# A change to a kernel

A Trainium2 kernel in Tile for eight cores. Each change is traced through the code before it is run; then its result is given, and at the end why.

## The inputs

From the reference program:

~~~python
kernel_name = 'mk_recurrent_d1_jaxref_r8_341a5f'
_drawn_inputs = setup_float32
def setup_float32(seed: int=0):
    np.random.seed(seed)
    _w = jnp.asarray
    def _L0_attn_setup():
        import jax, jax.numpy as jnp
        import numpy as np
        import math
        B, S, DM = (1, 256, 512)
        H, HKV, HD = (32, 8, 128)
        EPS = 1e-06
        NEG_INF = -1e+30
        def _alibi_slopes(n_heads: int) -> np.ndarray:
            start = 2 ** (-2 ** (-(math.log2(n_heads) - 3)))
            return np.array([start * start ** i for i in range(n_heads)], dtype=np.float32)
        def _rmsnorm(t, w):
            tf = t.astype(jnp.float32)
            inv = jax.lax.rsqrt(jnp.mean(tf * tf, axis=-1, keepdims=True) + EPS)
            return (tf * inv * w).astype(t.dtype)
        key = jax.random.key(0)
        ks = jax.random.split(key, 5)
        std = 0.02
        return {'x': jax.random.normal(ks[0], (B, S, DM), dtype=jnp.float32), 'Wq': jax.random.normal(ks[1], (H * HD, DM), dtype=jnp.float32) * std, 'Wk': jax.random.normal(ks[2], (HKV * HD, DM), dtype=jnp.float32) * std, 'Wv': jax.random.normal(ks[3], (HKV * HD, DM), dtype=jnp.float32) * std, 'Wo': jax.random.normal(ks[4], (H * HD, DM), dtype=jnp.float32).T * (std / math.sqrt(2 * 32)), 'q_norm_w': jnp.ones((HD,), dtype=jnp.float32), 'k_norm_w': jnp.ones((HD,), dtype=jnp.float32)}
    _L0_attn_in = _L0_attn_setup()
    def _L0_ffn_setup():
        import jax, jax.numpy as jnp
        import numpy as np
        B, S, H, I = (4, 256, 512, 1376)
        key = jax.random.key(0)
        k0, k1, k2, k3 = jax.random.split(key, 4)
        scale = 0.02
        return {'x': jax.random.normal(k0, (B, S, H), dtype=jnp.float32), 'w_gate': jax.random.normal(k1, (I, H), dtype=jnp.float32) * scale, 'w_up': jax.random.normal(k2, (I, H), dtype=jnp.float32) * scale, 'w_down': jax.random.normal(k3, (H, I), dtype=jnp.float32) * scale}
    _L0_ffn_in = _L0_ffn_setup()
    _d = {'L0_attn_x': _L0_attn_in['x'], 'L0_attn_Wq': _L0_attn_in['Wq'], 'L0_attn_Wk': _L0_attn_in['Wk'], 'L0_attn_Wv': _L0_attn_in['Wv'], 'L0_attn_Wo': _L0_attn_in['Wo'], 'L0_attn_q_norm_w': _L0_attn_in['q_norm_w'], 'L0_attn_k_norm_w': _L0_attn_in['k_norm_w'], 'L0_ffn_w_gate': _L0_ffn_in['w_gate'], 'L0_ffn_w_up': _L0_ffn_in['w_up'], 'L0_ffn_w_down': _L0_ffn_in['w_down']}
    _x0 = _d['L0_attn_x']
    _d['L0_attn_x'] = jax.random.normal(jax.random.fold_in(jax.random.key(0), 1), (2, 1024, 512), dtype=_x0.dtype)
    del _x0
    return _d
def setup_float32(seed=0):
    import zlib
    import numpy as np
    out = dict(_drawn_inputs(seed))
    spreads = {'L0_attn_q_norm_w': (1.0, 0.6), 'L0_attn_k_norm_w': (1.0, 0.6)}
    factors = {'L0_attn_Wq': 8.0,
     'L0_attn_Wk': 8.0,
     'L0_attn_Wv': 8.0,
     'L0_attn_Wo': 8.0,
     'L0_ffn_w_gate': 8.0,
     'L0_ffn_w_up': 8.0,
     'L0_ffn_w_down': 8.0}
    for name, (base, spread) in spreads.items():
        noise = np.random.default_rng([zlib.crc32(name.encode()), seed]).standard_normal(out[name].shape)
        drawn = base * np.exp(spread * noise) if base else spread * noise
        out[name] = jnp.asarray(drawn.astype(out[name].dtype))
    for name, factor in factors.items():
        out[name] = (out[name] * factor).astype(out[name].dtype)
    return out
def setup_inputs():
    return {k: jnp.asarray(v).astype(jnp.bfloat16) for k, v in setup_float32(0).items()}
~~~

## The kernel

This version passes the check below.

~~~python
import math
from contextlib import ExitStack
import numpy as np
import concourse.bass as bass
from concourse import mybir
from concourse.kernels.custom_comms.mesh import tile_mesh_allgather_device, tile_mesh_einops_device
F = mybir.ActivationFunctionType
A = mybir.AluOpType
X8 = ("core_a", "core_b", "hbm")
G8 = [list(range(8))]
SHIFT = 32.0
FULL = 16.0
S, DM, H, HKV, HD, I = 1024, 512, 32, 8, 128, 1376
AC = [(0, 0, 4), (0, 4, 4), (1, 4, 4), (1, 0, 4)]
CH = [(0, 0, 0, 4, 0), (1, 0, 4, 4, 64), (2, 1, 4, 4, 64), (3, 1, 0, 2, 0), (3, 1, 2, 2, 32)]
def input_shard_spec():
    return {
        "L0_attn_Wq": (X8, None),
        "L0_attn_Wk": (X8, None),
        "L0_attn_Wv": (X8, None),
        "L0_attn_Wo": (None, X8),
    }
def _slopes():
    start = 2 ** (-(2 ** (-(math.log2(H) - 3))))
    s = np.array([start * start**i for i in range(H)], dtype=np.float32)
    return np.ascontiguousarray(s.reshape(8, 4)).astype(np.float32)
def kernel(tc, ins, outs):
    nc = tc.nc
    bf, f32, i32 = mybir.dt.bfloat16, mybir.dt.float32, mybir.dt.int32
    x, out = ins["L0_attn_x"], outs[0]
    pid = nc.gpsimd.partition_id()
    slopes_d = nc.inline_tensor(_slopes())
    with (
        tc.sbuf_pool(name="const", bufs=1) as cp,
        tc.sbuf_pool(name="work", bufs=2) as wp,
        tc.psum_pool(name="ps", bufs=2) as ps,
        tc.manual_schedule(engines={mybir.EngineType.SP, mybir.EngineType.Pool}),
        ExitStack() as early,
    ):
        xf = x.rearrange("b s d -> (b s) d")
        of = out.rearrange("b s d -> (b s) d")
        ep = early.enter_context(tc.sbuf_pool(name="early", bufs=1))
        wqkv = ep.tile([128, 4, 768], bf, name="wqkv")
        xT = [ep.tile([128, 4, 1024], bf, name=f"xT{b}") for b in range(2)]
        xt = ep.tile([128, 8, 512], bf, name="xt")
        xo2 = cp.tile([128, 2, 512], bf, name="xo2")
        slo = cp.tile([128, 4], f32, name="slo")
        qkn = cp.tile([128, 2], bf, name="qkn")
        def load_xT(b, half):
            nc.sync.dma_start_transpose(out=xT[b][:, :, half * 512 : half * 512 + 512], in_=x[b][half * 512 : half * 512 + 512, :])
        nc.sync.dma_start_transpose(out=wqkv[:, :, 0:512], in_=ins["L0_attn_Wq"][:, :])
        nc.sync.dma_start_transpose(out=wqkv[:, :, 512:640], in_=ins["L0_attn_Wk"][:, :])
        nc.sync.dma_start_transpose(out=wqkv[:, :, 640:768], in_=ins["L0_attn_Wv"][:, :])
        load_xT(0, 0)
        xv = xf.rearrange("(t p) d -> p t d", p=128)
        nc.sync.dma_start(out=xt[:, 0:4], in_=xv[:, 0:4])
        load_xT(0, 1)
        nc.sync.dma_start(out=xt[:, 4:8], in_=xv[:, 4:8])
        load_xT(1, 0)
        nc.scalar.dma_start(out=qkn[:, 0:1], in_=ins["L0_attn_q_norm_w"].rearrange("(p o) -> p o", o=1))
        nc.scalar.dma_start(out=qkn[:, 1:2], in_=ins["L0_attn_k_norm_w"].rearrange("(p o) -> p o", o=1))
        slo1 = cp.tile([1, 4], f32, name="slo1")
        nc.gpsimd.dma_start(out=slo1[:], in_=slopes_d[bass.ds(pid, 1), :])
        cpl = cp.tile([128, 1], f32, name="cpl")
        nc.vector.memset(cpl[:], SHIFT)
        ones = cp.tile([128, 128], bf, name="ones")
        nc.vector.memset(ones[:], 1.0 / 512)
        u = ep.tile([128, 1024], f32, name="u")
        nc.gpsimd.iota(u[:], pattern=[[-1, 1024]], base=0, channel_multiplier=1, allow_small_or_imprecise_dtypes=True)
        nc.gpsimd.affine_select(out=u[:], in_=u[:], pattern=[[1, 1024]], compare_op=A.is_ge, fill=-1e30, base=0, channel_multiplier=-1)
        idn = cp.tile([128, 128], bf, name="idn")
        nc.gpsimd.memset(idn[:], 0.0)
        nc.gpsimd.affine_select(out=idn[:], in_=idn[:], pattern=[[-1, 128]], compare_op=A.not_equal, fill=1.0, base=0, channel_multiplier=1)
        sel = cp.tile([128, 240], bf, name="sel")
        nc.vector.memset(sel[:], 0.0)
        vx = [cp.tile([128, 8, 129], bf, name=f"vx{b}") for b in range(2)]
        for b in range(2):
            nc.gpsimd.memset(vx[b][:, :, 128:129], 1.0)
        qkw = cp.tile([128, 1], f32, name="qkw")
        nc.vector.tensor_tensor(out=qkw[:], in0=qkn[:, 0:1], in1=qkn[:, 1:2], op=A.mult)
        onef = cp.tile([1, 128], f32, name="onef")
        nc.vector.memset(onef[:], 1.0)
        wc = ep.tile([128, 4, 768], bf, name="wc")
        wm = ep.tile([128, 768], bf, name="wm")
        psl = ps.tile([128, 4], f32, name="psl", tag="o")
        def means():
            nc.tensor.matmul(psl[:], lhsT=onef[:], rhs=slo1[:], start=True, stop=True)
            nc.vector.tensor_copy(slo[:], psl[:])
            for c0, c1 in ((0, 512), (512, 768)):
                pm = ps.tile([128, 512], f32, name="pm", tag="m")
                for k in range(4):
                    nc.tensor.matmul(pm[:, 0 : c1 - c0], lhsT=ones[:], rhs=wqkv[:, k, c0:c1], start=k == 0, stop=k == 3)
                nc.vector.tensor_copy(wm[:, c0:c1], pm[:, 0 : c1 - c0])
                for k in range(4):
                    nc.vector.tensor_tensor(out=wc[:, k, c0:c1], in0=wqkv[:, k, c0:c1], in1=wm[:, c0:c1], op=A.subtract)
        def selector():
            with nc.allow_low_precision("a sum of one 1 and seven 0"):
                nc.vector.reduce_sum(out=sel[:, 112:128], in_=idn[:].rearrange("p (r t) -> p t r", t=16), axis=mybir.AxisListType.X)
            nc.vector.tensor_scalar(out=sel[:, 112:128], in0=sel[:, 112:128], scalar1=0.25, scalar2=None, op0=A.mult)
        dec = cp.tile([128, 4, 1024], bf, name="dec")
        def decays():
            for h in range(4):
                nc.scalar.activation(dec[:, h, :], u[:], F.Exp, scale=slo[:, h : h + 1], bias=cpl[:])
        def rsqrt(dst, src, shp, nm):
            y = wp.tile(shp, f32, name=f"y{nm}", bufs=2)
            t = wp.tile(shp, f32, name=f"t{nm}", bufs=2)
            nc.vector.tensor_scalar(out=y[:].bitcast(i32), in0=src.bitcast(i32), scalar1=-0.5, scalar2=float(0x5F3759DF), op0=A.mult, op1=A.add)
            for it in range(3):
                o = dst if it == 2 else y[:]
                nc.vector.tensor_tensor(out=t[:], in0=y[:], in1=y[:], op=A.mult)
                nc.vector.scalar_tensor_tensor(out=t[:], in0=t[:], scalar=-0.5, in1=src, op0=A.mult, op1=A.mult)
                nc.vector.scalar_tensor_tensor(out=o, in0=t[:], scalar=1.5, in1=y[:], op0=A.add, op1=A.mult)
        mv = cp.tile([128, 16, 2], f32, name="mv")
        ve = cp.tile([128, 16], f32, name="ve")
        rv = cp.tile([128, 16], f32, name="rv")
        def sums(t0, between=None):
            st = wp.tile([128, 2, 6], f32, name="st")
            for i in range(2):
                nc.vector.bn_stats(out=st[:, i], in_=xt[:, (t0 + i) % 8, :])
                if between and i == 0:
                    between()
            return st
        def variances(t0, st):
            for i in range(2):
                nc.vector.bn_aggr(out=mv[:, t0 + i], in_=st[:, i])
            nc.vector.tensor_scalar(out=ve[:, t0 : t0 + 2].unsqueeze(2), in0=mv[:, t0 : t0 + 2, 1:2], scalar1=1e-5, scalar2=None, op0=A.add)
        def rstd(t0):
            nc.scalar.sqrt(rv[:, t0 : t0 + 2], ve[:, t0 : t0 + 2])
            nc.vector.reciprocal(rv[:, t0 : t0 + 2], rv[:, t0 : t0 + 2])
        qkT = [cp.tile([128, 8, 5, 128], bf, name=f"qkT{b}") for b in range(2)]
        kT = [cp.tile([128, 1024], bf, name=f"kT{b}") for b in range(2)]
        def qkv_units(b, t0):
            st = {}
            T = b * 8 + t0
            def mm(i):
                def q():
                    if i == 0:
                        st["ssq"] = wp.tile([128, 2, 5], f32, name="ssq", bufs=3)
                        st["p2"] = ps.tile([128, 2, 256], f32, name="p2", tag="mo"[T // 2 % 2])
                    p1 = ps.tile([128, 512], f32, name="p1", tag="s", bufs=4)
                    st[i] = p1
                    for k in range(4):
                        nc.tensor.matmul(p1[:], lhsT=xT[b][:, k, (t0 + i) * 128 : (t0 + i + 1) * 128], rhs=wc[:, k, 0:512], start=k == 0, stop=k == 3)
                    squares(i, range(4))
                def kv():
                    for k in range(4):
                        nc.tensor.matmul(st["p2"][:, i, :], lhsT=xT[b][:, k, (t0 + i) * 128 : (t0 + i + 1) * 128], rhs=wc[:, k, 512:768], start=k == 0, stop=k == 3)
                    if i == 1:
                        squares(0, (4,))
                        squares(1, (4,))
                return [q, kv]
            def squares(i, js):
                for j in js:
                    junk = ep.tile([128, 128], bf, name="junk", bufs=2)
                    src = st[i][:, j * 128 : (j + 1) * 128] if j < 4 else st["p2"][:, i, 0:128]
                    nc.scalar.activation(junk[:], src, F.Square, accum_out=st["ssq"][:, i, j : j + 1])
            def vcopy():
                for i in range(2):
                    nc.scalar.mul(vx[b][:, t0 + i, 0:128], st["p2"][:, i, 128:256], rv[:, T + i : T + i + 1])
            def norm1():
                st["z"] = z = wp.tile([128, 2, 5], f32, name="z", bufs=2)
                nc.vector.scalar_tensor_tensor(out=z[:], in0=st["ssq"][:], scalar=1e6 / 128, in1=ve[:, T : T + 2].unsqueeze(2).to_broadcast([128, 2, 5]), op0=A.mult, op1=A.add)
            def norm2():
                z = st["z"]
                ri = wp.tile([128, 2, 5], f32, name="ri", bufs=2)
                nc.scalar.activation(z[:], z[:], F.Sqrt, scale=1e-6)
                nc.vector.reciprocal(ri[:], z[:])
                qk = ep.tile([128, 2, 5, 128], bf, name="qk", bufs=2)
                nc.vector.tensor_tensor(out=qk[:, :, 4], in0=st["p2"][:, :, 0:128], in1=ri[:, :, 4:5].to_broadcast([128, 2, 128]), op=A.mult)
                for i in range(2):
                    nc.vector.tensor_tensor(
                        out=qk[:, i, 0:4],
                        in0=st[i][:].rearrange("p (h d) -> p h d", h=4),
                        in1=ri[:, i, 0:4].unsqueeze(2).to_broadcast([128, 4, 128]),
                        op=A.mult,
                    )
                nc.sync.dma_start_transpose(out=qkT[b][:, t0 : t0 + 2].rearrange("p t h d -> p (t h) d"), in_=qk[:].rearrange("p t h d -> p (t h d)"))
                after_pair(b, t0)
            (qa, ka), (qb, kb) = mm(0), mm(1)
            return qa, qb, ka, kb, vcopy, norm1, norm2
        def scale_k(b, t0, n):
            nc.vector.tensor_scalar(out=kT[b][:, t0 * 128 : (t0 + n) * 128].rearrange("p (t d) -> p t d", t=n), in0=qkT[b][:, t0 : t0 + n, 4, :], scalar1=qkw[:], scalar2=None, op0=A.mult)
        okt = cp.tile([128, 64], f32, name="okt")
        def flag_into(dst):
            ri = rinv[:].rearrange("p b h q -> p (b h q)")
            t = wp.tile([128, 64], f32, name="okl", bufs=1)
            nc.vector.tensor_scalar(out=t[:], in0=ri, scalar1=math.exp(16.0 - SHIFT), scalar2=None, op0=A.is_le)
            nc.vector.scalar_tensor_tensor(out=okt[:], in0=ri, scalar=1e-37, in1=t[:], op0=A.is_ge, op1=A.mult)
            cnt = wp.tile([128, 1], bf, name="cnt", bufs=1)
            with nc.allow_low_precision("counts up to 64 are exact"):
                nc.vector.reduce_sum(out=cnt[:], in_=okt[:], axis=mybir.AxisListType.X)
            pc = ps.tile([128, 1], f32, name="pc", tag="o")
            nc.tensor.matmul(pc[:], lhsT=ones[:], rhs=cnt[:], start=True, stop=True)
            nc.vector.tensor_scalar(out=dst, in0=pc[:], scalar1=FULL, scalar2=None, op0=A.is_lt)
        wgT = cp.tile([128, 4, I], bf, name="wgT")
        wuT = cp.tile([128, 4, I], bf, name="wuT")
        wdT = cp.tile([128, 11, 512], bf, name="wdT")
        woT = cp.tile([128, 4, 512], bf, name="woT")
        HI = 688
        def tload(o, i):
            return lambda: nc.sync.dma_start_transpose(out=o, in_=i)
        gu = [
            tload(wT[:, :, r0 : r0 + HI], ins[nm][r0 : r0 + HI, :])
            for r0 in (0, HI)
            for wT, nm in ((wgT, "L0_ffn_w_gate"), (wuT, "L0_ffn_w_up"))
        ]
        wd = [tload(wdT[:, a : a + n, :], ins["L0_ffn_w_down"][:, c0 : c0 + n * 128]) for a, n, c0 in ((0, 5, 0), (5, 5, 640), (10, 1, I - 128))]
        loads = {
            (0, 0): [lambda: load_xT(1, 1)],
            (0, 2): [],
            (0, 4): gu[0:1],
            (0, 6): [tload(woT[:], ins["L0_attn_Wo"][:, :])],
            (1, 0): gu[1:2],
            (1, 2): gu[2:3],
            (1, 4): gu[3:4],
            (1, 6): wd,
        }
        def after_pair(b, t0):
            for f in loads[b, t0]:
                f()
        xnoT = [cp.tile([128, 4, 128], bf, name=f"xnoT{b}") for b in range(2)]
        inter = cp.tile([128, 11, 256], bf, name="inter")
        gate = cp.tile([128, 2, 512], f32, name="gate")
        def own_loads():
            for b in range(2):
                rows = x[b].rearrange("(k r t) d -> k r t d", r=8, t=16)
                for k in range(8):
                    nc.gpsimd.dma_start(out=xo2[k * 16 : k * 16 + 16, b, :], in_=rows[k, bass.ds(pid, 1), :, :].rearrange("r t d -> (r t) d"))
        def own_ln(b):
            def f():
                st = wp.tile([128, 6], f32, name="st")
                m2 = wp.tile([128, 2], f32, name="m2")
                v1 = wp.tile([128, 1], f32, name="v1")
                r1 = wp.tile([128, 1], f32, name="r1")
                nc.vector.bn_stats(out=st[:], in_=xo2[:, b, :])
                nc.vector.bn_aggr(out=m2[:], in_=st[:])
                nc.vector.tensor_scalar(out=v1[:], in0=m2[:, 1:2], scalar1=1e-5, scalar2=None, op0=A.add)
                rsqrt(r1[:], v1[:], [128, 1], "o")
                xn = wp.tile([128, 512], bf, name="xn")
                nc.vector.tensor_scalar(out=xn[:], in0=xo2[:, b, :], scalar1=m2[:, 0:1], scalar2=r1[:], op0=A.subtract, op1=A.mult)
                pT = ps.tile([128, 4, 128], bf, name="m", tag="m")
                for k in range(4):
                    nc.tensor.transpose(pT[:, k, :], xn[:, k * 128 : (k + 1) * 128], idn[:])
                nc.vector.tensor_copy(xnoT[b][:], pT[:])
            return f
        def ffn_up(i):
            st = {}
            def half(w):
                def f():
                    c0 = i * 128 if i < 10 else I - 128
                    if w == 0:
                        st["p"] = ps.tile([128, 512], f32, name="m", tag="m")
                    pg = st["p"]
                    for b in range(2):
                        for k in range(4):
                            nc.tensor.matmul(pg[:, w * 256 + b * 128 : w * 256 + b * 128 + 128], lhsT=(wgT, wuT)[w][:, k, c0 : c0 + 128], rhs=xnoT[b][:, k, :], start=k == 0, stop=k == 3)
                    if w == 1:
                        th = wp.tile([128, 256], f32, name="th", bufs=2)
                        nc.scalar.activation(th[:], pg[:, 0:256], F.Tanh, scale=0.5)
                        t1 = wp.tile([128, 256], f32, name="t1", bufs=2)
                        nc.vector.scalar_tensor_tensor(out=t1[:], in0=th[:], scalar=1.0, in1=pg[:, 0:256], op0=A.add, op1=A.mult)
                        nc.vector.tensor_tensor(out=inter[:, i, :], in0=t1[:], in1=pg[:, 256:512], op=A.mult)
                return f
            return [half(0), half(1)]
        def ffn_down(b):
            st = {}
            def part(i0, i1):
                def f():
                    if i0 == 0:
                        st["p"] = ps.tile([128, 512], f32, name="m", tag="m")
                        if b == 0:
                            nc.vector.memset(wdT[0:32, 10, :], 0.0)
                    pg = st["p"]
                    for i in range(i0, i1):
                        nc.tensor.matmul(pg[:], lhsT=inter[:, i, b * 128 : b * 128 + 128], rhs=wdT[:, i, :], start=i == 0, stop=i == 10)
                    if i1 == 11:
                        th = wp.tile([128, 512], f32, name="thd", bufs=1)
                        nc.scalar.activation(th[:], pg[:], F.Tanh, scale=0.25)
                        nc.vector.scalar_tensor_tensor(out=gate[:, b, :], in0=th[:], scalar=1.0, in1=pg[:], op0=A.add, op1=A.mult)
                return f
            return [part(0, 3), part(3, 6), part(6, 9), part(9, 11)]
        rinv = cp.tile([128, 2, 4, 8], f32, name="rinv")
        SC = 1.0 / math.sqrt(HD)
        loc, ats, attnTs, parts, reds = {}, {}, {}, {}, {}
        def s_units(n):
            c, h = divmod(n, 4)
            b, q0, nqb = AC[c]
            segs = [(kb, max(q0, kb), (q0 + nqb - max(q0, kb)) * 128) for kb in range(q0 + nqb)]
            banks = []
            for sg in sorted(segs, key=lambda g: -g[2]):
                for bk in banks:
                    if sum(g[2] for g in bk) + sg[2] <= 512:
                        bk.append(sg)
                        break
                else:
                    banks.append([sg])
            def unit(bk):
                def f():
                    pt = ps.tile([128, 512], f32, name="pt", tag="s", bufs=4)
                    pr = wp.tile([128, 512], bf, name="pr", bufs=20)
                    off = 0
                    for kb, qs, wd in bk:
                        nc.tensor.matmul(pt[:, off : off + wd], lhsT=kT[b][:, kb * 128 : (kb + 1) * 128], rhs=qkT[b][:, qs : q0 + nqb, h, :], start=True, stop=True)
                        loc[n, kb] = (pr, off, qs)
                        off += wd
                    nc.scalar.activation(pr[:, 0:off], pt[:, 0:off], F.Exp, scale=SC)
                    off = 0
                    for kb, qs, wd in bk:
                        c0 = (qs - kb) * 128
                        nc.vector.tensor_tensor(out=pr[:, off : off + wd], in0=pr[:, off : off + wd], in1=dec[:, h, c0 : c0 + wd], op=A.mult)
                        off += wd
                return f
            return [unit(bk) for bk in banks]
        def pv_units(n):
            c, h = divmod(n, 4)
            b, q0, nqb = AC[c]
            st = {}
            def unit(half, j, k0, k1):
                def f():
                    qb = q0 + half * 2 + j
                    if n not in ats:
                        ats[n] = wp.tile([128, nqb, 128], bf, name=f"at{nqb}", tag="at", bufs=3)
                    if j == 0 and k0 == 0:
                        st["po"] = ps.tile([128, 2, 129], f32, name="o", tag="o")
                    po = st["po"]
                    for kb in range(k0, k1):
                        pr, off, qs = loc[n, kb]
                        o = off + (qb - qs) * 128
                        nc.tensor.matmul(po[:, j, :], lhsT=pr[:, o : o + 128], rhs=vx[b][:, kb, :], start=kb == 0, stop=kb == qb)
                    if j == 1 and k1 == qb + 1:
                        ri = rinv[:, b, h, q0 + half * 2 : q0 + half * 2 + 2]
                        nc.vector.reciprocal(ri.unsqueeze(2), po[:, :, 128:129])
                        if n >= 13:
                            for i in range(2):
                                nc.scalar.mul(ats[n][:, half * 2 + i, :], po[:, i, 0:128], ri[:, i : i + 1])
                            return
                        nc.vector.tensor_tensor(out=ats[n][:, half * 2 : half * 2 + 2, :], in0=po[:, :, 0:128], in1=ri.unsqueeze(2).to_broadcast([128, 2, 128]), op=A.mult)
                return f
            us = []
            for half in range(nqb // 2):
                for j in range(2):
                    nk = q0 + half * 2 + j + 1
                    cuts = [0, nk] if nk <= 4 else [0, nk // 2, nk]
                    us += [unit(half, j, a, e) for a, e in zip(cuts, cuts[1:])]
            return us
        def t_unit(n, j0=0, nj=None):
            def f():
                c, h = divmod(n, 4)
                nqb = AC[c][2]
                js = range(j0, j0 + (nj or nqb))
                if h == 0 and j0 == 0:
                    attnTs[c] = wp.tile([128, 4, nqb * 128], bf, name=f"attnT{nqb}", tag="attnT", bufs=2)
                pT = ps.tile([128, len(js) * 128], bf, name="m", tag="m")
                for j in js:
                    nc.tensor.transpose(pT[:, (j - j0) * 128 : (j - j0 + 1) * 128], ats[n][:, j, :], idn[:])
                nc.vector.tensor_copy(attnTs[c][:, h, j0 * 128 : js.stop * 128], pT[:])
            return f
        def oproj(c, tag="m", src=None):
            ac, b, q0, nqb, co = CH[c]
            ac, o = src or (ac, (q0 - AC[ac][1]) * 128)
            st = {}
            def unit(k, h0, h1):
                def f():
                    if k == 0 and h0 == 0:
                        parts[c] = wp.tile([128, nqb, 512], bf, name=f"part{nqb}", tag="part", bufs=2)
                    if h0 == 0:
                        st[k] = ps.tile([128, 512], f32, name="pp", tag=tag, bufs=4 if tag == "s" else 2)
                    for h in range(h0, h1):
                        nc.tensor.matmul(st[k][:], lhsT=attnTs[ac][:, h, o + k * 128 : o + k * 128 + 128], rhs=woT[:, h, :], start=h == 0, stop=h == 3)
                    if h1 == 4:
                        if tag == "s" and k % 2:
                            nc.vector.tensor_copy(parts[c][:, k, :], st[k][:])
                        else:
                            nc.scalar.copy(parts[c][:, k, :], st[k][:])
                return f
            if tag == "s":
                return [unit(k, 0, 3) for k in range(nqb)], [unit(k, 3, 4) for k in range(nqb)]
            return [unit(k, 0, 4) for k in range(nqb)]
        recv, every, sem_of, block = {}, {}, {}, {}
        def open_block(cs, stream, flag=None):
            def f():
                for c in cs:
                    recv[c] = lp.tile([128, CH[c][3], 512], bf, name=f"recv{CH[c][3]}", tag="recv", bufs=3)
                    every[c] = lp.tile([128, 8, 520 if c == flag else 512], bf, name=f"every{c == flag}", tag="every", bufs=4)
                block["st"] = st = ExitStack()
                block["cc"] = cc = st.enter_context(tc.collective(replica_groups=G8, shared_outs=[t[:] for c in cs for t in (recv[c], every[c])], sems=2 * len(cs), stream=stream))
                for i, c in enumerate(cs):
                    sem_of[c] = cc.sems[2 * i : 2 * i + 2]
            return f
        def close_block():
            block["st"].close()
        def scatter(c):
            def f():
                cc, sem = block["cc"], sem_of[c][0]
                inc = cc.remote_dma_broadcast_einops(recv[c][:], parts[c][:], remote_sem=sem, rearrange="R (S a) b f -> S (R a) b f")
                cc.wait_inc(sem, inc, acquire=[recv[c][:]])
            return f
        def final(c, flag=False):
            def f():
                _, b, q0, nqb, co = CH[c]
                w = nqb * 16
                r = slice(co, co + w)
                fo = fo_last if flag else wp.tile([128, 512], bf, name="fo", tag="fo", bufs=2)
                pf = ps.tile([128, 512], f32, name="m", tag="m")
                for k in range(nqb):
                    z0 = 112 - (q0 + k) * 16
                    nc.tensor.matmul(pf[0 : co + w, :], lhsT=sel[:, z0 : z0 + co + w], rhs=recv[c][:, k, :], start=k == 0, stop=k == nqb - 1)
                prod = wp.tile([128, 512], bf, name="prod", bufs=1)
                nc.vector.tensor_tensor(out=prod[r], in0=pf[r, :], in1=gate[r, b, :], op=A.mult)
                nc.vector.tensor_tensor(out=fo[r, 0:512], in0=prod[r], in1=xo2[r, b, :], op=A.add)
                n = 520 if flag else 512
                cc, sem = block["cc"], sem_of[c][1]
                ev = every[c]
                inc = cc.remote_dma_broadcast_einops(ev[r], fo[r, 0:n], remote_sem=sem, repeat="R p f -> S p R f")
                cc.wait_inc(sem, inc, acquire=[ev[r]])
                for k in range(nqb):
                    row = b * S + (q0 + k) * 128
                    q = nc.scalar if flag and k else nc.sync
                    q.dma_start(out=of[row : row + 128, :].rearrange("(r t) f -> t r f", r=8), in_=ev[co + k * 16 : co + k * 16 + 16, :, 0:512])
            return f
        def exact(b):
            out = (wgT, wuT)[b]
            rel = dec[:, 0:2, :].rearrange("p a k -> p (a k)").bitcast(f32)
            sc = dec[:, 2:4, :].rearrange("p a k -> p (a k)").bitcast(f32)
            msk = wdT[:, 0:4, :].rearrange("p a k -> p (a k)").bitcast(f32)
            pe = inter[:, 0:4, :].rearrange("p a k -> p (a k)")
            pk = inter[:, 4:8, :].rearrange("p a k -> p (a k)")
            at = inter[:, 8, 0:128]
            mx = cp.tile([128, 4], f32, name=f"mx{b}")
            nc.gpsimd.iota(rel, pattern=[[1, 1024]], base=128, channel_multiplier=-1, allow_small_or_imprecise_dtypes=True)
            with tc.For_i(0, 8, 1) as j:
                nc.vector.tensor_scalar(out=rel, in0=rel, scalar1=-128.0, scalar2=None, op0=A.add)
                nc.vector.tensor_scalar(out=msk, in0=rel, scalar1=0.0, scalar2=-1e30, op0=A.is_gt, op1=A.mult)
                with tc.For_i(0, 4, 1) as h:
                    nc.vector.tensor_copy(mx[:, 3:4], slo[:, bass.ds(h, 1)])
                    for a in range(0, 1024, 512):
                        pt = ps.tile([128, 512], f32, name="pt", tag="s", bufs=4)
                        nc.tensor.matmul(pt[:], lhsT=qkT[b][:, bass.ds(j, 1), bass.ds(h, 1), :], rhs=kT[b][:, a : a + 512], start=True, stop=True)
                        nc.scalar.mul(sc[:, a : a + 512], pt[:], SC)
                    nc.vector.scalar_tensor_tensor(out=sc, in0=rel, scalar=mx[:, 3:4], in1=sc, op0=A.mult, op1=A.add)
                    nc.vector.tensor_tensor(out=sc, in0=sc, in1=msk, op=A.add)
                    nc.vector.reduce_max(out=mx[:, 0:1], in_=sc, axis=mybir.AxisListType.X)
                    nc.vector.tensor_scalar(out=mx[:, 0:1], in0=mx[:, 0:1], scalar1=-1.0, scalar2=None, op0=A.mult)
                    nc.scalar.activation(pe, sc, F.Exp, bias=mx[:, 0:1], accum_out=mx[:, 1:2])
                    nc.vector.reciprocal(mx[:, 2:3], mx[:, 1:2])
                    pT = ps.tile([128, 1024], bf, name="m", tag="m")
                    for kb in range(8):
                        nc.tensor.transpose(pT[:, kb * 128 : (kb + 1) * 128], pe[:, kb * 128 : (kb + 1) * 128], idn[:])
                    nc.vector.tensor_copy(pk, pT[:])
                    po = ps.tile([128, 128], f32, name="o", tag="o")
                    for kb in range(8):
                        nc.tensor.matmul(po[:], lhsT=pk[:, kb * 128 : (kb + 1) * 128], rhs=vx[b][:, kb, 0:128], start=kb == 0, stop=kb == 7)
                    nc.vector.tensor_scalar(out=at, in0=po[:], scalar1=mx[:, 2:3], scalar2=None, op0=A.mult)
                    pA = ps.tile([128, 128], bf, name="m", tag="m")
                    nc.tensor.transpose(pA[:], at, idn[:])
                    nc.vector.tensor_copy(out[:, bass.ds(h, 1), bass.ds(j * 128, 128)], pA[:].unsqueeze(1))
        def merge(*streams):
            tagged = []
            for si, s in enumerate(streams):
                for i, f in enumerate(s):
                    tagged.append(((i + 0.5) / len(s), si, i, f))
            for *_, f in sorted(tagged, key=lambda g: g[:3]):
                f()
        def run(fs):
            for f in fs:
                f()
        own_loads()
        with tc.manual_schedule(engines={mybir.EngineType.Activation, mybir.EngineType.DVE}):
            means()
            decays()
            variances(0, sums(0))
            variances(2, sums(2))
            nc.sync.dma_start(out=xt[:, 0:4], in_=xv[:, 8:12])
            prev = None
            for i, (b, t0) in enumerate((b, t0) for b in range(2) for t0 in range(0, 8, 2)):
                qa, qb, ka, kb, vcopy, norm1, norm2 = qkv_units(b, t0)
                if prev:
                    prev()
                qa()
                qb()
                rstd(i * 2)
                ka()
                kb()
                vcopy()
                if i < 6:
                    variances(i * 2 + 4, sums(i * 2 + 4, norm1))
                else:
                    norm1()
                if i == 1:
                    nc.sync.dma_start(out=xt[:, 4:8], in_=xv[:, 12:16])
                if i == 4:
                    scale_k(0, 0, 4)
                if i == 6:
                    scale_k(0, 4, 4)
                prev = norm2
            prev()
        for t0 in (0, 4):
            scale_k(1, t0, 4)
        early.close()
        lp = early.enter_context(tc.sbuf_pool(name="late", bufs=1))
        up = [ffn_up(i) for i in range(11)]
        dn = [ffn_down(b) for b in range(2)]
        fill = {
            1: [selector, own_ln(0), own_ln(1)],
            2: up[0] + up[1] + up[2],
            3: up[3] + up[4] + up[5],
            4: up[6] + up[7],
            5: up[8] + up[9],
            6: [open_block((0, 1), "a")] + up[10] + oproj(0),
            7: [scatter(0)] + dn[0],
            8: dn[1],
            9: oproj(1) + [scatter(1)],
            10: [final(0)],
            11: [final(1)],
            12: [close_block, open_block((2, 3, 4), "b", 4)] + [lambda: None] * 2 + oproj(2),
            13: [scatter(2)],
            15: [final(2)],
        }
        N = 4 * len(AC)
        run(s_units(0))
        for n in range(N - 1):
            pv = pv_units(n)
            if n:
                pv.insert(1, t_unit(n - 1))
            merge(s_units(n + 1), pv, fill.get(n, []))
        early.enter_context(tc.manual_schedule(engines={mybir.EngineType.PE}))
        pv = pv_units(N - 1)
        (a3, b3), (a4, b4) = oproj(3, "s"), oproj(4, "s")
        run(pv[0:2] + [t_unit(N - 2)] + fill[15] + pv[2:] + [t_unit(N - 1, 0, 2)] + a3 + [t_unit(N - 1, 2, 2)] + b3)
        scatter(3)()
        fo_last = cp.tile([128, 520], bf, name="fo_last")
        nc.vector.memset(fo_last[:, 512:520], 0.0)
        flag_into(fo_last[:, 512:513])
        run(a4 + b4)
        scatter(4)()
        final(3)()
        final(4, flag=True)()
        close_block()
        n_bad = cp.tile([128, 1], f32, name="n_bad")
        i_bad = cp.tile([128, 1], i32, name="i_bad")
        nc.vector.reduce_max(out=n_bad[32:33], in_=every[4][32:33, :, 512], axis=mybir.AxisListType.X)
        nc.vector.tensor_copy(i_bad[32:33], n_bad[32:33])
        unsafe = nc.values_load(i_bad[32:33, :], min_val=0, max_val=1)
        with tc.If(unsafe > 0):
            exact(0)
            exact(1)
            for c, (_, b, q0, _, _) in enumerate(CH):
                attnTs[c] = (wgT, wuT)[b]
                open_block((c,), "a")()
                run(oproj(c, src=(c, q0 * 128)))
                scatter(c)()
                final(c)()
                close_block()
~~~

## The check

Each version is built for the chip and then run in the instruction-level simulator with its race detector on. The run must end, and the outputs must be finite and agree with the reference within bounds. A version can fail by a data race, a semaphore race, a deadlock, NaN or inf, wrong values, a read of memory that it has not written, or a refusal by the build. The simulator fills memory that was never written with NaN and refuses most reads of bytes that still belong to an earlier tile. Tile gives a tile its slot at its first write; tiles of one tag take their slots in the order in which the code first writes them, while other ready work may be reordered; a deadlock over slots is found when the kernel is built.

## Change 1, to the kernel above

~~~diff
--- before.py
+++ after.py
@@ -101,15 +101,6 @@
         def decays():
             for h in range(4):
                 nc.scalar.activation(dec[:, h, :], u[:], F.Exp, scale=slo[:, h : h + 1], bias=cpl[:])
-        def rsqrt(dst, src, shp, nm):
-            y = wp.tile(shp, f32, name=f"y{nm}", bufs=2)
-            t = wp.tile(shp, f32, name=f"t{nm}", bufs=2)
-            nc.vector.tensor_scalar(out=y[:].bitcast(i32), in0=src.bitcast(i32), scalar1=-0.5, scalar2=float(0x5F3759DF), op0=A.mult, op1=A.add)
-            for it in range(3):
-                o = dst if it == 2 else y[:]
-                nc.vector.tensor_tensor(out=t[:], in0=y[:], in1=y[:], op=A.mult)
-                nc.vector.scalar_tensor_tensor(out=t[:], in0=t[:], scalar=-0.5, in1=src, op0=A.mult, op1=A.mult)
-                nc.vector.scalar_tensor_tensor(out=o, in0=t[:], scalar=1.5, in1=y[:], op0=A.add, op1=A.mult)
         mv = cp.tile([128, 16, 2], f32, name="mv")
         ve = cp.tile([128, 16], f32, name="ve")
         rv = cp.tile([128, 16], f32, name="rv")
@@ -123,10 +114,9 @@
         def variances(t0, st):
             for i in range(2):
                 nc.vector.bn_aggr(out=mv[:, t0 + i], in_=st[:, i])
-            nc.vector.tensor_scalar(out=ve[:, t0 : t0 + 2].unsqueeze(2), in0=mv[:, t0 : t0 + 2, 1:2], scalar1=1e-5, scalar2=None, op0=A.add)
-        def rstd(t0):
-            nc.scalar.sqrt(rv[:, t0 : t0 + 2], ve[:, t0 : t0 + 2])
-            nc.vector.reciprocal(rv[:, t0 : t0 + 2], rv[:, t0 : t0 + 2])
+            var = mv[:, t0 : t0 + 2, 1:2]
+            nc.gpsimd.tensor_scalar(out=ve[:, t0 : t0 + 2].unsqueeze(2), in0=var, scalar1=1e-5, scalar2=1e-6, op0=A.add, op1=A.mult)
+            nc.gpsimd.tensor_scalar(out=rv[:, t0 : t0 + 2].unsqueeze(2), in0=var, scalar1=1e-5, scalar2=-0.5, op0=A.add, op1=A.pow)
         qkT = [cp.tile([128, 8, 5, 128], bf, name=f"qkT{b}") for b in range(2)]
         kT = [cp.tile([128, 1024], bf, name=f"kT{b}") for b in range(2)]
         def qkv_units(b, t0):
@@ -153,18 +143,16 @@
                 for j in js:
                     junk = ep.tile([128, 128], bf, name="junk", bufs=2)
                     src = st[i][:, j * 128 : (j + 1) * 128] if j < 4 else st["p2"][:, i, 0:128]
-                    nc.scalar.activation(junk[:], src, F.Square, accum_out=st["ssq"][:, i, j : j + 1])
+                    nc.scalar.activation(junk[:], src, F.Square, scale=128.0**-0.5, accum_out=st["ssq"][:, i, j : j + 1])
             def vcopy():
                 for i in range(2):
                     nc.scalar.mul(vx[b][:, t0 + i, 0:128], st["p2"][:, i, 128:256], rv[:, T + i : T + i + 1])
             def norm1():
-                st["z"] = z = wp.tile([128, 2, 5], f32, name="z", bufs=2)
-                nc.vector.scalar_tensor_tensor(out=z[:], in0=st["ssq"][:], scalar=1e6 / 128, in1=ve[:, T : T + 2].unsqueeze(2).to_broadcast([128, 2, 5]), op0=A.mult, op1=A.add)
+                st["ri"] = ri = wp.tile([128, 2, 5], f32, name="ri", bufs=3)
+                for i in range(2):
+                    nc.gpsimd.tensor_scalar(out=ri[:, i], in0=st["ssq"][:, i], scalar1=ve[:, T + i : T + i + 1], scalar2=-0.5, op0=A.add, op1=A.pow)
             def norm2():
-                z = st["z"]
-                ri = wp.tile([128, 2, 5], f32, name="ri", bufs=2)
-                nc.scalar.activation(z[:], z[:], F.Sqrt, scale=1e-6)
-                nc.vector.reciprocal(ri[:], z[:])
+                ri = st["ri"]
                 qk = ep.tile([128, 2, 5, 128], bf, name="qk", bufs=2)
                 nc.vector.tensor_tensor(out=qk[:, :, 4], in0=st["p2"][:, :, 0:128], in1=ri[:, :, 4:5].to_broadcast([128, 2, 128]), op=A.mult)
                 for i in range(2):
@@ -179,7 +167,7 @@
             (qa, ka), (qb, kb) = mm(0), mm(1)
             return qa, qb, ka, kb, vcopy, norm1, norm2
         def scale_k(b, t0, n):
-            nc.vector.tensor_scalar(out=kT[b][:, t0 * 128 : (t0 + n) * 128].rearrange("p (t d) -> p t d", t=n), in0=qkT[b][:, t0 : t0 + n, 4, :], scalar1=qkw[:], scalar2=None, op0=A.mult)
+            nc.gpsimd.tensor_scalar(out=kT[b][:, t0 * 128 : (t0 + n) * 128].rearrange("p (t d) -> p t d", t=n), in0=qkT[b][:, t0 : t0 + n, 4, :], scalar1=qkw[:], scalar2=None, op0=A.mult)
         okt = cp.tile([128, 64], f32, name="okt")
         def flag_into(dst):
             ri = rinv[:].rearrange("p b h q -> p (b h q)")
@@ -230,14 +218,12 @@
             def f():
                 st = wp.tile([128, 6], f32, name="st")
                 m2 = wp.tile([128, 2], f32, name="m2")
-                v1 = wp.tile([128, 1], f32, name="v1")
                 r1 = wp.tile([128, 1], f32, name="r1")
                 nc.vector.bn_stats(out=st[:], in_=xo2[:, b, :])
                 nc.vector.bn_aggr(out=m2[:], in_=st[:])
-                nc.vector.tensor_scalar(out=v1[:], in0=m2[:, 1:2], scalar1=1e-5, scalar2=None, op0=A.add)
-                rsqrt(r1[:], v1[:], [128, 1], "o")
+                nc.gpsimd.tensor_scalar(out=r1[:], in0=m2[:, 1:2], scalar1=1e-5, scalar2=-0.5, op0=A.add, op1=A.pow)
                 xn = wp.tile([128, 512], bf, name="xn")
-                nc.vector.tensor_scalar(out=xn[:], in0=xo2[:, b, :], scalar1=m2[:, 0:1], scalar2=r1[:], op0=A.subtract, op1=A.mult)
+                nc.gpsimd.tensor_scalar(out=xn[:], in0=xo2[:, b, :], scalar1=m2[:, 0:1], scalar2=r1[:], op0=A.subtract, op1=A.mult)
                 pT = ps.tile([128, 4, 128], bf, name="m", tag="m")
                 for k in range(4):
                     nc.tensor.transpose(pT[:, k, :], xn[:, k * 128 : (k + 1) * 128], idn[:])
@@ -478,12 +464,12 @@
                     prev()
                 qa()
                 qb()
-                rstd(i * 2)
                 ka()
                 kb()
                 vcopy()
                 if i < 6:
-                    variances(i * 2 + 4, sums(i * 2 + 4, norm1))
+                    norm1()
+                    variances(i * 2 + 4, sums(i * 2 + 4))
                 else:
                     norm1()
                 if i == 1:
@@ -493,7 +479,9 @@
                 if i == 6:
                     scale_k(0, 4, 4)
                 prev = norm2
+            run(s_units(0))
             prev()
+        tc.no_sync_barrier()
         for t0 in (0, 4):
             scale_k(1, t0, 4)
         early.close()
@@ -517,7 +505,6 @@
             15: [final(2)],
         }
         N = 4 * len(AC)
-        run(s_units(0))
         for n in range(N - 1):
             pv = pv_units(n)
             if n:
~~~

### Trace

1. Hunks in order.
 - `rsqrt` goes, and with it tags `yo` and `to` in `wp`.
 - `variances` moves the `ve` write to Pool, now `(var+1e-5)*1e-6`, and writes `rv` there too; `rstd` goes.
 - `squares` gets `scale=128.0**-0.5`.
 - `norm1` and `norm2`: tag `z` goes; `ri` gets `bufs=3` and is written on Pool.
 - `scale_k` moves from DVE to Pool.
 - `own_ln`: tag `v1` goes; `r1` and `xn` are computed on Pool.
 - The main loop drops `rstd`, and `norm1` comes before `sums`.
 - `run(s_units(0))` moves in front of the last `prev()`, inside the Activation/DVE manual section, touching PSUM tag `s` (4 banks) and tag `pr`.
 - `tc.no_sync_barrier()` is new.

2. Removed names: who still uses them? `rsqrt` was called only in `own_ln`, which now writes `r1` by `op1=A.pow`. `rstd` was called only in the loop, and that line goes. `st["z"]` was read only in `norm2`, which now reads `st["ri"]`. No dangling name remains.

3. Arithmetic of the norm. Before: z = ssq·1e6/128 + (var+1e-5), then sqrt(1e-6·z) = sqrt(ssq/128 + 1e-6(var+1e-5)), then a reciprocal. After: the ACTIVATE squares x·128^-0.5, so ssq is already the mean; `ve` holds 1e-6(var+1e-5); `ri` = (ssq+ve)^-0.5. The two are equal. `rv` = (var+1e-5)^-0.5 equals the old sqrt and reciprocal. The bases are positive because both epsilons are added, so pow meets no negative base. `ve` has no other reader, so its new scale harms nothing.

4. Are the Pool operands legal? The Trainium skill's PSUM page says that GpSimd cannot touch PSUM. `mv`, `ve`, `rv`, `ssq`, `ri`, `qkT`, `kT`, `qkw`, `xo2`, `m2`, `r1` and `xn` are all `sbuf_pool` tiles. `p2` and `p1` are still read by `nc.scalar` and `nc.vector`. The pointer scalars `ve[:, T+i:T+i+1]`, `qkw`, `m2[:, 0:1]` and `r1` are `[128,1]` f32, and the one pair of pointers (in `xn`) shares a dtype. Shapes: `var` is [128,2,1] against `ve[...].unsqueeze(2)` [128,2,1]; `ri[:, i]` and `ssq[:, i]` are [128,5]; `scale_k` is [128,4,128] on both sides. The Trainium skill does not say whether Pool implements `pow`; that leaves some risk and is no evidence of a refusal.

5. Do consecutive Pool instructions read across cores? `variances` writes `ve`, and a later `norm1` reads it on the same partitions; `r1` to `xn` likewise. Core k serves the same 16 partitions each time, and Tile adds the semaphores for these tracked tiles.

6. Are the statistics written before they are read? Before the loop, `variances(0)` and `variances(2)` fill columns 0 to 3. Trip i=0 reads `rv` 0,1 in `vcopy` and `ve` 0,1 in `norm1`, then fills 4,5. Trip 1 reads 2,3 and fills 6,7. Trip 5 fills 14,15. Trip 7 reads 14,15. The `xt` reload at i=1 still follows `sums(6)` in program order, and `sums(8)` comes at i=2. All columns are covered.

7. Slots of `ri`, `ssq` and `qk`. `ri` of trip i is written at trip i and last read by `norm2` at trip i+1, before `norm1` of i+1: one or two alive of 3. `ssq` is allocated in `q` at trip i and last read by `norm1(i)`. No pile-up.

8. Can Pool in program order stall DVE in a ring? At i=4 Pool has `norm1(4)`, then the `variances(12)` work, then `scale_k(0,0,4)`, which needs the transposes issued by `norm2` of trips 0 and 1, already written on SP. At i=6, `scale_k(0,4,4)` needs `norm2(3)`, called at the start of trip 4. `norm1(7)` sits behind it and waits only for older work. `norm2(7)` on DVE waits for `norm1(7)`. Neither Pool instruction waits on later DVE work. The last `scale_k(1, …)` need the transpose of `norm2(7)`, which is written earlier.

9. The moved `s_units(0)`: n=0 gives b=0, q0=0, nqb=4; widths 512, 384, 256, 128 pack into [512], [384,128], [256]. So there are three `pt`. It reads `kT[0]` columns 0–511 (written by `scale_k(0,0,4)` at i=4), `qkT[0]` blocks 0–3 and `dec`. `loc`, `s_units` and `run` are all defined above the call. These operands are in place.

10. Can tag `s` run out? At that point the two `p1` of trip 7 are alive, because their readers in `norm2(7)` now come after the three units on the in-order DVE. Trip 6's `p1` were read by `norm2(6)` at the head of trip 7, so two banks are free. `pt0` and `pt1` take them. `pt2` needs a third: is it stuck behind a `p1` of trip 7, while `norm2(7)` is stuck behind `pt2`'s multiply? A fixed rotation would make that ring. Slots come from a free pool at first write, however, and `pt0`'s last reader is `nc.scalar.activation(pr[:, 0:off], pt[:, 0:off], F.Exp...)`, which needs only its matmul and ACT's earlier work. ACT's earlier work is `squares` and `vcopy` of trip 7, none of which waits for `norm2(7)`. So `pt0` frees its bank, `pt2` takes it, and DVE goes on to `norm2(7)`. The ring is open, with two working banks.

11. `pr` takes three of 20 slots; `pv_units(0)` reads them later through `loc`. Tag order `s`: `p1` of trip 7, three `pt`, then the `pt` of n=1, as in the code.

12. `own_ln` on Pool: `r1` follows `bn_aggr`; `xn` feeds the transposes. Pool's earlier entries are `scale_k(1, …)`, which have finite waits. `xo2` comes from Pool's own DMAs, tracked by semaphore.

13. `tc.no_sync_barrier()`: its body is not printed, so no behaviour is assumed beyond the call. It stands after all DVE and ACT work of the section and before `early.close()`. The releases of `early` tiles still depend on their accessors. Space: tags are removed and `ri` adds one 40-byte buffer, so the sum does not matter.

14. Weighing. No certain fault was found. The riskiest access is the third `pt` in tag `s` while two `p1` are held; it is closed by the exp that releases `pt0` independently of `norm2`. What remains is `pow` on Pool and the unseen barrier. The forecast is a pass.

Verdict before the run: it passes the check (chance of passing: 80 in 100).

### Result

The version was refused by the build.

~~~text
AssertionError: tensor_scalar on nc.gpsimd: op0=add and op1=pow must each be one of bypass, add, subtract, mult, max, min, is_equal, is_gt, is_ge, is_le, is_lt, the Pool engine's TENSOR_SCALAR op set (neuron-cc: NCC_IXCG966 "Instruction engine check failed (Pool)"; a bit-vector op pair is a Vector-engine-only form there, NCC_IBIR766). not_equal and the bit-vector ops run on nc.vector.tensor_scalar; divide, pow, mod and abs_max on neither engine's tensor_scalar
~~~

## Trying a fix

The message refuses a `tensor_scalar` on `nc.gpsimd` whose `op0` is add and `op1` is pow: pow is outside Pool's set, and the last sentence denies it to `nc.vector.tensor_scalar` too. Change 1 wrote that pair three times: for `rv` in `variances`, `ri` in `norm1` and `r1` in `own_ln`. The first reached is `rv`, in `variances(0, sums(0))`; curing it alone would leave two. Steps 3 and 4 proved the algebra and operands but left the operation open. A repair must supply x^-0.5 from accepted operations. Moving pow to DVE fails, and an ACT `Sqrt` would bring back what the change removed. The deleted `rsqrt` uses only mult and add on DVE and passed before; the additions can stay on Pool.

~~~diff
--- before.py
+++ after.py
@@ -102,4 +102,13 @@
             for h in range(4):
                 nc.scalar.activation(dec[:, h, :], u[:], F.Exp, scale=slo[:, h : h + 1], bias=cpl[:])
+        def rsqrt(dst, src, shp, nm):
+            y = wp.tile(shp, f32, name=f"y{nm}", bufs=2)
+            t = wp.tile(shp, f32, name=f"t{nm}", bufs=2)
+            nc.vector.tensor_scalar(out=y[:].bitcast(i32), in0=src.bitcast(i32), scalar1=-0.5, scalar2=float(0x5F3759DF), op0=A.mult, op1=A.add)
+            for it in range(3):
+                o = dst if it == 2 else y[:]
+                nc.vector.tensor_tensor(out=t[:], in0=y[:], in1=y[:], op=A.mult)
+                nc.vector.scalar_tensor_tensor(out=t[:], in0=t[:], scalar=-0.5, in1=src, op0=A.mult, op1=A.mult)
+                nc.vector.scalar_tensor_tensor(out=o, in0=t[:], scalar=1.5, in1=y[:], op0=A.add, op1=A.mult)
         mv = cp.tile([128, 16, 2], f32, name="mv")
         ve = cp.tile([128, 16], f32, name="ve")
@@ -117,5 +126,6 @@
             var = mv[:, t0 : t0 + 2, 1:2]
             nc.gpsimd.tensor_scalar(out=ve[:, t0 : t0 + 2].unsqueeze(2), in0=var, scalar1=1e-5, scalar2=1e-6, op0=A.add, op1=A.mult)
-            nc.gpsimd.tensor_scalar(out=rv[:, t0 : t0 + 2].unsqueeze(2), in0=var, scalar1=1e-5, scalar2=-0.5, op0=A.add, op1=A.pow)
+            nc.gpsimd.tensor_scalar(out=rv[:, t0 : t0 + 2].unsqueeze(2), in0=var, scalar1=1e-5, scalar2=None, op0=A.add)
+            rsqrt(rv[:, t0 : t0 + 2], rv[:, t0 : t0 + 2], [128, 2], "v")
         qkT = [cp.tile([128, 8, 5, 128], bf, name=f"qkT{b}") for b in range(2)]
         kT = [cp.tile([128, 1024], bf, name=f"kT{b}") for b in range(2)]
@@ -151,5 +161,6 @@
                 st["ri"] = ri = wp.tile([128, 2, 5], f32, name="ri", bufs=3)
                 for i in range(2):
-                    nc.gpsimd.tensor_scalar(out=ri[:, i], in0=st["ssq"][:, i], scalar1=ve[:, T + i : T + i + 1], scalar2=-0.5, op0=A.add, op1=A.pow)
+                    nc.gpsimd.tensor_scalar(out=ri[:, i], in0=st["ssq"][:, i], scalar1=ve[:, T + i : T + i + 1], scalar2=None, op0=A.add)
+                rsqrt(ri[:], ri[:], [128, 2, 5], "z")
             def norm2():
                 ri = st["ri"]
@@ -222,5 +233,6 @@
                 nc.vector.bn_stats(out=st[:], in_=xo2[:, b, :])
                 nc.vector.bn_aggr(out=m2[:], in_=st[:])
-                nc.gpsimd.tensor_scalar(out=r1[:], in0=m2[:, 1:2], scalar1=1e-5, scalar2=-0.5, op0=A.add, op1=A.pow)
+                nc.gpsimd.tensor_scalar(out=r1[:], in0=m2[:, 1:2], scalar1=1e-5, scalar2=None, op0=A.add)
+                rsqrt(r1[:], r1[:], [128, 1], "o")
                 xn = wp.tile([128, 512], bf, name="xn")
                 nc.gpsimd.tensor_scalar(out=xn[:], in0=xo2[:, b, :], scalar1=m2[:, 0:1], scalar2=r1[:], op0=A.subtract, op1=A.mult)
~~~

No `pow` remains, and every remaining Pool `tensor_scalar` uses add, subtract or mult. `rsqrt` may work in place: `dst` is written only after the last read of `src`. Its `y` and `t` tiles are at most 40 bytes each. `norm1(7)` now runs on DVE ahead of `s_units(0)` but waits only for PE, ACT and earlier Pool work, so step 10 holds. The unseen `no_sync_barrier` and a hidden slot order remain as risks. Chance of passing: 80 in 100.

The patched version passed the check.

The run confirms that no refused operation is left and that the values stay in bounds; the patched version was not run on a chip. The patch cures the fault for the check. It gives up part of the change: the powers of `rv`, `ri` and `r1` run on DVE, not Pool. "Moving pow to DVE fails" is shown for `tensor_scalar` only, the one form that the message names. The three sites were not tested apart.

## Why change 1 failed

The deciding rule is the builder's, and the message is its source: an op is accepted or refused for one form of instruction on one engine. The message gives no memory, shape or dtype of an operand as a ground for this refusal. Before the change these lines were protected because the kernel contained no pow: its inverse roots came from `rsqrt`, or from a square root on ACT followed by `nc.vector.reciprocal`.

On a chip. The build refuses this version, so no program exists and nothing reaches a chip.

The trace in hindsight. Step 4 went wrong. It raised the question of `pow` and dropped it as "no evidence of a refusal". It tested memory, shape and pointer dtype, but not the op against the instruction form, and step 14 carried the gap into a pass.

The printed code gave a hint: the passing kernel has no `A.pow` at all. Three new uses of an op that the kernel had never used, moved to another engine as well, deserved more weight than the slot ring of step 10. The exact op list is a rule of the builder, so only someone who knew it could be certain.

Steps 3 and 5 hold against the code. The version with change 1 alone was never built, so no run tested step 10 there; the patched version keeps the moved `run(s_units(0))` and `tc.no_sync_barrier()`, and it was built and passed.

To carry over. When a change moves arithmetic to another engine, or brings in a new op, check each op of each new instruction against what that engine's form of the instruction accepts. Legal memory, shapes and dtypes do not make the op legal, and an op that the passing kernel never uses deserves the first look.
